# A change to a kernel

A Trainium2 kernel in raw Bass. Each change is traced through the code before it is run; then its result is given, and at the end why.

## The inputs

The reference program's inputs, by name, type and shape:

~~~text
r_bottom_output: float32 [2048, 128]
ids: int32 [2048, 26]
tbl_0: float32 [1000, 128]
tbl_1: float32 [1250, 128]
tbl_2: float32 [1250, 128]
tbl_3: float32 [1250, 128]
tbl_4: float32 [1250, 128]
tbl_5: float32 [1000, 128]
tbl_6: float32 [1250, 128]
tbl_7: float32 [1000, 128]
tbl_8: float32 [1250, 128]
tbl_9: float32 [125000, 128]
tbl_10: float32 [12500, 128]
tbl_11: float32 [1000, 128]
tbl_12: float32 [1250, 128]
tbl_13: float32 [1000, 128]
tbl_14: float32 [1000, 128]
tbl_15: float32 [1000, 128]
tbl_16: float32 [12500, 128]
tbl_17: float32 [1250, 128]
tbl_18: float32 [1000, 128]
tbl_19: float32 [12500, 128]
tbl_20: float32 [1250, 128]
tbl_21: float32 [12500, 128]
tbl_22: float32 [1250, 128]
tbl_23: float32 [1000, 128]
tbl_24: float32 [12500, 128]
tbl_25: float32 [1000, 128]
W_top1: float32 [479, 512]
b_top1: float32 [512]
W_top2: float32 [512, 256]
b_top2: float32 [256]
W_top3: float32 [256, 1]
~~~

## The kernel

This version passes the check below.

~~~python
from contextlib import ExitStack
import numpy as np
import concourse.bass as bass
from concourse import mybir
F32 = mybir.dt.float32
F16 = mybir.dt.float16
BF16 = mybir.dt.bfloat16
I32 = mybir.dt.int32
ALU = mybir.AluOpType
ACT = mybir.ActivationFunctionType
P = 128
BATCH = 2048
D = 128
NTAB = 26
NF = NTAB + 1
FP = 32
TILES = BATCH // P
TB = 2
BLOCKS = TILES // TB
NB = TB * P
S = 4
Q = P // S
QB = TB * Q
UQ = 16
UNITS = Q // UQ
K = (NF - 1) // 2
FC = 9
PC = FC * K
NC = NF // FC
GW = NF + K
H1, H2 = 512, 256
V = 1000
VP = 125
VC = V // VP
SPLIT = 3
ONEHOT = [0, 5, 7, 11, 13, 14, 15]
X = len(ONEHOT)
GATHERED = [f for f in range(NTAB) if f not in ONEHOT]
NG = len(GATHERED)
ORDER = [0] + [f + 1 for f in GATHERED] + [f + 1 for f in ONEHOT]
def cut(total, sizes):
    out, at = [], 0
    for n in sizes:
        out.append(range(at, at + n))
        at += n
    assert at == total
    return out
ROWS = cut(NG + 1, [4] * 4 + [3, 1])
PICKS = [range(NG + 1 + r.start, NG + 1 + r.stop) for r in cut(X, [2, 2, X - 4])]
NR = len(ROWS)
STEPS = [("pick", 0, 0), ("gram", 1, 0), ("rows", 0, 0), ("gram", 1, 1), ("rows", 0, 1), ("pick", 0, 1),
         ("rows", 0, 2), ("pick", 0, 2), ("rows", 0, 3), ("pick", 1, 0), ("rows", 0, 4), ("rows", 0, 5),
         ("pick", 1, 1), ("gram", 0, 0), ("rows", 1, 0), ("gram", 0, 1), ("rows", 1, 1), ("dense", 1),
         ("rows", 1, 2), ("pick", 1, 2), ("rows", 1, 3), ("dense", 2), ("rows", 1, 4), ("rows", 1, 5), ("dense", 3)]
GROUP_AT = {step: n for n, step in enumerate(s for s in STEPS if s[0] in ("pick", "rows"))}
GROUPS = len(GROUP_AT)
RING = 3
assert GROUPS % RING == 0
ROWS_END = [GROUP_AT["rows", t, NR - 1] + 1 for t in range(TB)]
PICKS_END = [max(GROUP_AT["pick", t, g] for g in range(len(PICKS))) + 1 for t in range(TB)]
TILE_START = [min(n for s, n in GROUP_AT.items() if s[1] == t) for t in range(TB)]
TILE_END = [max(n for s, n in GROUP_AT.items() if s[1] == t) + 1 for t in range(TB)]
MLP = 7
def pair_rows():
    rows = []
    for f in range(NF):
        for k in range(1, K + 1):
            a, b = sorted((ORDER[f], ORDER[(f + k) % NF]))
            rows.append(a * NF - a * (a + 1) // 2 + b - a - 1)
    return rows
def wait(eng, sem, value):
    if isinstance(value, int) and value <= 0:
        return
    eng.wait_ge(sem, value)
def tower(nc, bottom, idx_rows, idx_cols, tables, w1p, w1b, b1, w2, b2, w3, consts, out):
    with ExitStack() as ctx:
        def sb(name, shape, dt=F32):
            return ctx.enter_context(nc.sbuf_tensor(name, shape, dt))
        def sem(name):
            return ctx.enter_context(nc.semaphore(name))
        const = sb("const", [P, P + VC])
        ident = const[:, 0:P]
        w1p_sb = sb("w1p_sb", [PC, NC, H1])
        w1b_sb = sb("w1b_sb", [P, H1])
        w2_sb = sb("w2_sb", [P, H1 // P, H2])
        w3_sb = sb("w3_sb", [P, H2 // P])
        b1_sb = sb("b1_sb", [P, H1 // P])
        b2_sb = sb("b2_sb", [P, H2 // P])
        parts = sb("parts", [VP, X, SPLIT, VC, D], BF16)
        raw = [sb(f"raw{n}", [VP, VC, D]) for n in range(2)]
        idx = [sb(f"idx{t}", [P, NG], I32) for t in range(TB)]
        rows = [sb(f"rows{t}", [P, NG + 1, D]) for t in range(TB)]
        ids32 = [sb(f"ids32_{t}", [P, X * P], I32) for t in range(TB)]
        ids16 = [sb(f"ids16_{t}", [P, X * P], F16) for t in range(TB)]
        onehot = [sb(f"onehot{t}", [VP, VC, X * P], BF16) for t in range(TB)]
        feat = [sb(f"feat{t}", [P, Q, S, FP]) for t in range(TB)]
        gram = sb("gram", [P, NF, QB])
        pairs = sb("pairs", [PC, NC, S, QB])
        botT = sb("botT", [P, S, TB, Q])
        h1 = sb("h1", [P, H1 // P, NB])
        h2 = sb("h2", [P, H2 // P, NB])
        y = sb("y", [1, BLOCKS, NB])
        scratch = nc.dram_tensor("scratch", (BLOCKS, P, GW, QB), F32, kind="Internal").ap()
        turn_ps = ctx.enter_context(nc.psum_tensor("turn_ps", [P, RING, 4, P], F32))
        gram_ps = ctx.enter_context(nc.psum_tensor("gram_ps", [P, 2, 512], F32))
        mlp_ps = ctx.enter_context(nc.psum_tensor("mlp_ps", [P, 2, 2, NB], F32))
        const_in = sem("const_in")
        weights_in = sem("weights_in")
        raw_in = [sem(f"raw_in{n}") for n in range(2)]
        split = sem("split")
        part_lo = sem("part_lo")
        pad_zero = sem("pad_zero")
        idx_in = [sem(f"idx_in{t}") for t in range(TB)]
        bottom_in = [sem(f"bottom_in{t}") for t in range(TB)]
        ids_in = [sem(f"ids_in{t}") for t in range(TB)]
        gathered = [[sem(f"gathered{t}_{k}") for k in range(len(ROWS))] for t in range(TB)]
        tile_open = sem("tile_open")
        group_done = sem("group_done")
        group_out = sem("group_out")
        ids_fp16 = sem("ids_fp16")
        onehot_done = sem("onehot_done")
        unit_done = sem("unit_done")
        unit_out = sem("unit_out")
        gram_stored = sem("gram_stored")
        pairs_in = [sem(f"pairs_in{c}") for c in range(NC)]
        bot_done = sem("bot_done")
        mlp_done = sem("mlp_done")
        mlp_out = sem("mlp_out")
        y_stored = sem("y_stored")
        block = ctx.enter_context(nc.Block())
        @block.sync
        def _(sp):
            def load_ids(b, t):
                T = TB * b + t
                wait(sp, ids_fp16, T - 1)
                sp.dma_start(ids32[t][:, :], idx_cols[T].to_broadcast((P, X * P))).then_inc(ids_in[t], 16)
            def load_tile(b, t):
                T = TB * b + t
                wait(sp, group_done, GROUPS * (b - 1) + ROWS_END[t])
                sp.dma_start(idx[t][:, :], idx_rows[T]).then_inc(idx_in[t], 16)
                sp.dma_start(rows[t][:, 0, :], bottom[T]).then_inc(bottom_in[t], 16)
            def store_gram(b):
                sp.wait_ge(unit_out, TB * UNITS * (b + 1))
                sp.dma_start(scratch[b, :, 0:NF, :], gram[:, :, :]).then_inc(gram_stored, 16)
                sp.dma_start(scratch[b, :, NF:GW, :], gram[:, 0:K, :]).then_inc(gram_stored, 16)
            def load_pairs(b):
                sp.wait_ge(gram_stored, 2 * 16 * (b + 1))
                sp.wait_ge(bot_done, b + 1)
                for c in range(NC):
                    for s in range(S):
                        flat = scratch[b, s * FP:(s + 1) * FP, :, :].rearrange("f g q -> (f g) q")
                        at = FC * c * (GW + 1) + 1
                        src = flat[at:at + FC * (GW + 1), :].rearrange("(f g) n -> f g n", g=GW + 1)[:, 0:K, :]
                        sp.dma_start(pairs[:, c, s, :], src).then_inc(pairs_in[c], 16)
            def store_y(first, end):
                sp.wait_ge(mlp_out, MLP * end)
                sp.dma_start(out[:, first:end, :], y[:, first:end, :]).then_inc(y_stored, 16)
            def load_raw(x):
                wait(sp, part_lo, x - 1)
                sp.dma_start(raw[x % 2][:, :, :], tables[ONEHOT[x]].rearrange("(c p) d -> p c d", p=VP))\
                    .then_inc(raw_in[x % 2], 16)
            load_tile(0, 0)
            load_ids(0, 0)
            sp.dma_start(const[:, :], consts).then_inc(const_in, 16)
            load_raw(0)
            load_raw(1)
            load_tile(0, 1)
            load_ids(0, 1)
            for x in range(2, X):
                load_raw(x)
            for dst, src in ((w1p_sb, w1p), (w1b_sb, w1b), (w2_sb, w2), (w3_sb, w3), (b1_sb, b1), (b2_sb, b2)):
                sp.dma_start(dst[:], src).then_inc(weights_in, 16)
            load_ids(1, 0)
            load_tile(1, 0)
            with sp.Fori(1, BLOCKS - 1) as i:
                load_ids(i, 1)
                load_tile(i, 1)
                store_gram(i - 1)
                load_ids(i + 1, 0)
                load_pairs(i - 1)
                load_tile(i + 1, 0)
            load_ids(BLOCKS - 1, 1)
            load_tile(BLOCKS - 1, 1)
            store_gram(BLOCKS - 2)
            load_pairs(BLOCKS - 2)
            store_gram(BLOCKS - 1)
            load_pairs(BLOCKS - 1)
            store_y(0, BLOCKS - 1)
            store_y(BLOCKS - 1, BLOCKS)
            sp.wait_ge(y_stored, 16 * 2)
        @block.gpsimd
        def _(pool):
            def gather_tile(b, t):
                pool.wait_ge(idx_in[t], 16 * (b + 1))
                wait(pool, group_done, GROUPS * (b - 1) + ROWS_END[t])
                pool.sem_inc(tile_open, 1)
                for k, group in enumerate(ROWS):
                    for j in group:
                        if j == 0:
                            continue
                        pool.indirect_dma_start(
                            rows[t][:, j, :], None, tables[GATHERED[j - 1]],
                            bass.IndirectOffsetOnAxis(ap=idx[t][:, j - 1:j], axis=0)).then_inc(gathered[t][k], 16)
            for t in range(TB):
                gather_tile(0, t)
            with pool.Fori(1, BLOCKS) as i:
                for t in range(TB):
                    gather_tile(i, t)
        @block.tensor
        def _(pe):
            def group_slot(b, n):
                wait(pe, group_out, GROUPS * b + n - RING + 1)
            def turn_rows(b, t, k):
                n = GROUP_AT["rows", t, k]
                group_slot(b, n)
                if k == 0:
                    pe.wait_ge(bottom_in[t], 16 * (b + 1))
                loads = len([j for j in ROWS[k] if j])
                pe.wait_ge(gathered[t][k], 16 * loads * (b + 1))
                for a, j in enumerate(ROWS[k]):
                    last = pe.transpose(turn_ps[:, n % RING, a, :], rows[t][:, j, :], ident)
                last.then_inc(group_done, 1)
            def pick_rows(b, t, g):
                n = GROUP_AT["pick", t, g]
                group_slot(b, n)
                pe.wait_ge(onehot_done, TB * b + t + 1)
                for a, j in enumerate(PICKS[g]):
                    x = j - NG - 1
                    if isinstance(b, int) and t == 0:
                        pe.wait_ge(part_lo, x + 1)
                    for c in range(VC):
                        for m in range(SPLIT):
                            last = pe.matmul(turn_ps[:, n % RING, a, :], parts[:, x, m, c, :],
                                             onehot[t][:, c, x * P:(x + 1) * P],
                                             start=(c == 0 and m == 0), stop=(c == VC - 1 and m == SPLIT - 1))
                last.then_inc(group_done, 1)
            def gram_unit(b, t, u):
                T = TB * b + t
                if u == 0:
                    pe.wait_ge(group_out, GROUPS * b + TILE_END[t])
                wait(pe, unit_out, UNITS * T + u - 1)
                for r in range(UQ):
                    for s in range(S):
                        last = pe.matmul(gram_ps[s * FP:(s + 1) * FP, u % 2, r * NF:(r + 1) * NF],
                                         feat[t][:, u * UQ + r, s, :], feat[t][:, u * UQ + r, s, 0:NF],
                                         start=(r == 0), stop=True, skip_group_check=True)
                last.then_inc(unit_done, 1)
            def dense(b, layer):
                if layer == 1:
                    pe.wait_ge(bot_done, b + 1)
                    if isinstance(b, int) and b == 0:
                        pe.wait_ge(weights_in, 16 * 6)
                    for j in range(4):
                        pe.matmul(mlp_ps[:, j // 2, j % 2, :], w1b_sb[:, j * P:(j + 1) * P],
                                  botT[:, :, :, :].rearrange("d s t q -> d (s t q)"),
                                  start=(j % 2 == 0), stop=False, skip_group_check=True)
                    for c in range(NC):
                        pe.wait_ge(pairs_in[c], 16 * S * (b + 1))
                        for j in range(4):
                            last = pe.matmul(mlp_ps[:, j // 2, j % 2, :], w1p_sb[:, c, j * P:(j + 1) * P],
                                             pairs[:, c, :, :].rearrange("p s q -> p (s q)"),
                                             start=False, stop=(c == NC - 1), skip_group_check=True)
                            if c == NC - 1:
                                last.then_inc(mlp_done, 1)
                elif layer == 2:
                    for j in range(2):
                        for c in range(4):
                            if j == 0:
                                pe.wait_ge(mlp_out, MLP * b + max(2, c + 1))
                            last = pe.matmul(mlp_ps[:, j, 0, :], w2_sb[:, c, j * P:(j + 1) * P], h1[:, c, :],
                                             start=(c == 0), stop=(c == 3))
                        last.then_inc(mlp_done, 1)
                else:
                    for c in range(2):
                        pe.wait_ge(mlp_out, MLP * b + 5 + c)
                        last = pe.matmul(mlp_ps[0:1, 0, 0, :], w3_sb[:, c:c + 1], h2[:, c, :],
                                         start=(c == 0), stop=(c == 1))
                    last.then_inc(mlp_done, 1)
            def block_steps(b):
                for step in STEPS:
                    if step[0] == "pick":
                        pick_rows(b, *step[1:])
                    elif step[0] == "rows":
                        turn_rows(b, *step[1:])
                    elif step[0] == "gram" and step[1] == 0:
                        gram_unit(b, 0, step[2])
                    elif isinstance(b, int) and b == 0:
                        continue
                    elif step[0] == "gram":
                        gram_unit(b - 1, 1, step[2])
                    else:
                        dense(b - 1, step[1])
            pe.wait_ge(const_in, 16)
            pe.wait_ge(pad_zero, TB)
            block_steps(0)
            with pe.Fori(1, BLOCKS) as i:
                block_steps(i)
            for u in range(UNITS):
                gram_unit(BLOCKS - 1, 1, u)
            for layer in (1, 2, 3):
                dense(BLOCKS - 1, layer)
        @block.scalar
        def _(act):
            def group_copy(b, kind, t, k):
                n = GROUP_AT[kind, t, k]
                group = ROWS[k] if kind == "rows" else PICKS[k]
                act.wait_ge(group_done, GROUPS * b + n + 1)
                if n == TILE_START[t]:
                    wait(act, unit_done, UNITS * (TB * (b - 1) + t + 1))
                    wait(act, bot_done, b)
                act.activation(feat[t][:, :, :, group.start:group.stop].rearrange("d q s f -> d f s q"),
                               turn_ps[:, n % RING, 0:len(group), :].rearrange("d f (s q) -> d f s q", s=S),
                               ACT.Copy).then_inc(group_out, 1)
            def bottom_copy(b):
                act.wait_ge(group_out, GROUPS * (b + 1))
                for t in range(TB):
                    last = act.activation(botT[:, :, t, :], feat[t][:, :, :, 0].rearrange("d q s -> d s q"), ACT.Copy)
                last.then_inc(bot_done, 1)
            def dense_copy(b, layer):
                for j in {1: range(4), 2: range(4, 6), 3: range(6, 7)}[layer]:
                    act.wait_ge(mlp_done, MLP * b + (j // 2 * 2 + 2 if layer == 1 else j + 1))
                    if layer == 1:
                        last = act.activation(h1[:, j, :], mlp_ps[:, j // 2, j % 2, :], ACT.Relu,
                                              bias=b1_sb[:, j:j + 1])
                    elif layer == 2:
                        last = act.activation(h2[:, j - 4, :], mlp_ps[:, j - 4, 0, :], ACT.Relu,
                                              bias=b2_sb[:, j - 4:j - 3])
                    else:
                        last = act.activation(y[0:1, b, :].rearrange("p (t s q) -> p s t q", s=S, t=TB),
                                              mlp_ps[0:1, 0, 0, :].rearrange("p (s t q) -> p s t q", s=S, t=TB),
                                              ACT.Copy)
                    last.then_inc(mlp_out, 1)
            def block_steps(b):
                for step in STEPS:
                    if step[0] in ("pick", "rows"):
                        group_copy(b, *step)
                    elif step[0] == "dense" and not (isinstance(b, int) and b == 0):
                        dense_copy(b - 1, step[1])
                bottom_copy(b)
            block_steps(0)
            act.wait_ge(weights_in, 16 * 6)
            with act.Fori(1, BLOCKS) as i:
                block_steps(i)
            for layer in (1, 2, 3):
                dense_copy(BLOCKS - 1, layer)
        @block.vector
        def _(dve):
            def onehots(b, t):
                dve.wait_ge(ids_in[t], 16 * (b + 1))
                dve.tensor_copy(ids16[t][:, :], ids32[t][:, :]).then_inc(ids_fp16, 1)
                dve.wait_ge(ids_fp16, TB * b + t + 1)
                wait(dve, group_done, GROUPS * (b - 1) + PICKS_END[t])
                for c in range(VC):
                    last = dve.tensor_scalar(onehot[t][:, c, :], ids16[t][0:VP, :], const[0:VP, P + c:P + c + 1],
                                             None, ALU.is_equal)
                last.then_inc(onehot_done, 1)
            def gram_copy(T, t):
                if t == 0:
                    wait(dve, gram_stored, 16 * T)
                for u in range(UNITS):
                    dve.wait_ge(unit_done, UNITS * T + u + 1)
                    at = t * Q + u * UQ
                    dve.tensor_copy(gram[:, :, at:at + UQ].rearrange("p g q -> p q g"),
                                    gram_ps[:, u % 2, 0:UQ * NF].rearrange("p (q g) -> p q g", g=NF))\
                       .then_inc(unit_out, 1)
            for t in range(TB):
                dve.memset(feat[t][:, :, :, NF:FP], 0.0).then_inc(pad_zero, 1)
            dve.wait_ge(const_in, 16)
            onehots(0, 0)
            for x in range(X):
                whole = raw[x % 2]
                dve.wait_ge(raw_in[x % 2], 16 * (x // 2 + 1))
                dve.tensor_copy(parts[:, x, 0, :, :], whole[:, :, :]).then_inc(split, 1)
                dve.wait_ge(split, 3 * x + 1)
                dve.tensor_tensor(whole[:, :, :], whole[:, :, :], parts[:, x, 0, :, :], ALU.subtract)\
                   .then_inc(split, 1)
                dve.wait_ge(split, 3 * x + 2)
                dve.tensor_copy(parts[:, x, 1, :, :], whole[:, :, :]).then_inc(split, 1)
                dve.wait_ge(split, 3 * x + 3)
                dve.tensor_tensor(parts[:, x, 2, :, :], whole[:, :, :], parts[:, x, 1, :, :], ALU.subtract)\
                   .then_inc(part_lo, 1)
            onehots(0, 1)
            gram_copy(0, 0)
            with dve.Fori(1, BLOCKS) as i:
                onehots(i, 0)
                gram_copy(2 * i - 1, 1)
                onehots(i, 1)
                gram_copy(2 * i, 0)
            gram_copy(TILES - 1, 1)
def kernel(**inputs):
    import concourse.bacc as bacc
    from concourse.bass_utils import run_bass_kernel_spmd
    nc = bacc.Bacc("TRN2", target_bir_lowering=False, num_devices=1)
    arrays = {}
    def given(name, a):
        a = np.ascontiguousarray(a)
        arrays[name] = a
        return nc.dram_tensor(name, a.shape, mybir.dt.from_np(a.dtype), kind="ExternalInput").ap()
    ids = np.asarray(inputs["ids"])
    w1 = np.asarray(inputs["W_top1"])
    npairs = NF * K
    bottom = given("bottom", np.asarray(inputs["r_bottom_output"]).reshape(TILES, P, D))
    idx_rows = given("idx_rows", ids[:, GATHERED].reshape(TILES, P, NG))
    idx_cols = given("idx_cols", ids[:, ONEHOT].reshape(TILES, P, X).transpose(0, 2, 1).reshape(TILES, 1, X * P))
    tables = [given(f"tbl_{f}", inputs[f"tbl_{f}"]) for f in range(NTAB)]
    w1p = given("w1p", w1[pair_rows()].reshape(NC, PC, H1).transpose(1, 0, 2))
    w1b = given("w1b", w1[npairs:])
    b1 = given("b1", np.asarray(inputs["b_top1"]).reshape(H1 // P, P).T)
    w2 = given("w2", np.asarray(inputs["W_top2"]).reshape(H1 // P, P, H2).transpose(1, 0, 2))
    b2 = given("b2", np.asarray(inputs["b_top2"]).reshape(H2 // P, P).T)
    w3 = given("w3", np.asarray(inputs["W_top3"]).reshape(H2 // P, P).T)
    consts = np.zeros((P, P + VC), np.float32)
    consts[:, 0:P] = np.eye(P)
    consts[:, P:] = np.arange(P)[:, None] + VP * np.arange(VC)[None, :]
    consts = given("consts", consts)
    out = nc.dram_tensor("out", (1, BLOCKS, NB), F32, kind="ExternalOutput").ap()
    tower(nc, bottom, idx_rows, idx_cols, tables, w1p, w1b, b1, w2, b2, w3, consts, out)
    r = run_bass_kernel_spmd(nc, [arrays], core_ids=[0])
    return r.results[0]["out"].reshape(BATCH, 1)
~~~

## The check

Each version is built for the chip and then run in the instruction-level simulator with its race detector on. The run must end, and the outputs must be finite and agree with the reference within bounds. A version can fail by a data race, a semaphore race, a deadlock, NaN or inf, wrong values, a read of memory that it has not written, or a refusal by the build. The simulator fills memory that was never written with NaN and refuses most reads of bytes that still belong to an earlier tile.

## Change 1, to the kernel above

~~~diff
--- before.py
+++ after.py
@@ -33,34 +33,44 @@
 VP = 125
 VC = V // VP
 SPLIT = 3
-ONEHOT = [0, 5, 7, 11, 13, 14, 15]
-X = len(ONEHOT)
-GATHERED = [f for f in range(NTAB) if f not in ONEHOT]
-NG = len(GATHERED)
-ORDER = [0] + [f + 1 for f in GATHERED] + [f + 1 for f in ONEHOT]
-def cut(total, sizes):
-    out, at = [], 0
+PICKABLE = [0, 5, 7, 11, 13, 14, 15]
+TABLE_AT = [f for f in range(NTAB) if f not in PICKABLE] + PICKABLE
+X = len(PICKABLE)
+X0 = NF - X
+FIRST_PICK = [X0 + 1, X0]
+ORDER = [0] + [f + 1 for f in TABLE_AT]
+def cut(start, sizes, end):
+    out = []
     for n in sizes:
-        out.append(range(at, at + n))
-        at += n
-    assert at == total
+        out.append(range(start, start + n))
+        start += n
+    assert start == end
     return out
-ROWS = cut(NG + 1, [4] * 4 + [3, 1])
-PICKS = [range(NG + 1 + r.start, NG + 1 + r.stop) for r in cut(X, [2, 2, X - 4])]
-NR = len(ROWS)
+ROWS = [cut(0, [4, 4, 4, 4, 4, 1], FIRST_PICK[0]), cut(0, [4, 4, 4, 4, 3, 1], FIRST_PICK[1])]
+PICKS = [cut(FIRST_PICK[0], [2, 2, 2], NF), cut(FIRST_PICK[1], [3, 2, 2], NF)]
+NR, NP = 6, 3
+CUT_ORDER = list(range(1, X)) + [0]
 STEPS = [("pick", 0, 0), ("gram", 1, 0), ("rows", 0, 0), ("gram", 1, 1), ("rows", 0, 1), ("pick", 0, 1),
          ("rows", 0, 2), ("pick", 0, 2), ("rows", 0, 3), ("pick", 1, 0), ("rows", 0, 4), ("rows", 0, 5),
          ("pick", 1, 1), ("gram", 0, 0), ("rows", 1, 0), ("gram", 0, 1), ("rows", 1, 1), ("dense", 1),
          ("rows", 1, 2), ("pick", 1, 2), ("rows", 1, 3), ("dense", 2), ("rows", 1, 4), ("rows", 1, 5), ("dense", 3)]
+LAST_STEPS = [("pick", 0, 0), ("gram", 1, 0), ("rows", 0, 0), ("gram", 1, 1), ("rows", 0, 1), ("pick", 0, 1),
+              ("rows", 0, 2), ("pick", 0, 2), ("rows", 0, 3), ("pick", 1, 0), ("rows", 0, 4), ("rows", 0, 5),
+              ("pick", 1, 1), ("gram", 0, 0), ("gram", 0, 1), ("rows", 1, 0), ("rows", 1, 1), ("dense", 1),
+              ("bottom", 0), ("rows", 1, 2), ("pick", 1, 2), ("dense", 2), ("rows", 1, 3), ("dense", 3),
+              ("dense", 1, 0), ("rows", 1, 4), ("dense", 2, 0), ("dense", 3, 0), ("rows", 1, 5)]
 GROUP_AT = {step: n for n, step in enumerate(s for s in STEPS if s[0] in ("pick", "rows"))}
 GROUPS = len(GROUP_AT)
 RING = 3
 assert GROUPS % RING == 0
+assert list(GROUP_AT) == [s for s in LAST_STEPS if s[0] in ("pick", "rows")]
 ROWS_END = [GROUP_AT["rows", t, NR - 1] + 1 for t in range(TB)]
-PICKS_END = [max(GROUP_AT["pick", t, g] for g in range(len(PICKS))) + 1 for t in range(TB)]
+PICKS_END = [max(GROUP_AT["pick", t, g] for g in range(NP)) + 1 for t in range(TB)]
 TILE_START = [min(n for s, n in GROUP_AT.items() if s[1] == t) for t in range(TB)]
 TILE_END = [max(n for s, n in GROUP_AT.items() if s[1] == t) + 1 for t in range(TB)]
 MLP = 7
+RUNS = BLOCKS + 1
+SP_SAMPLES, POOL_SAMPLES = range(0, 3), range(3, S)
 def pair_rows():
     rows = []
     for f in range(NF):
@@ -88,19 +98,23 @@
         b2_sb = sb("b2_sb", [P, H2 // P])
         parts = sb("parts", [VP, X, SPLIT, VC, D], BF16)
         raw = [sb(f"raw{n}", [VP, VC, D]) for n in range(2)]
-        idx = [sb(f"idx{t}", [P, NG], I32) for t in range(TB)]
-        rows = [sb(f"rows{t}", [P, NG + 1, D]) for t in range(TB)]
+        idx = [sb(f"idx{t}", [P, FIRST_PICK[0] - 1], I32) for t in range(TB)]
+        rows = [sb(f"rows{t}", [P, FIRST_PICK[t], D]) for t in range(TB)]
         ids32 = [sb(f"ids32_{t}", [P, X * P], I32) for t in range(TB)]
         ids16 = [sb(f"ids16_{t}", [P, X * P], F16) for t in range(TB)]
         onehot = [sb(f"onehot{t}", [VP, VC, X * P], BF16) for t in range(TB)]
         feat = [sb(f"feat{t}", [P, Q, S, FP]) for t in range(TB)]
         gram = sb("gram", [P, NF, QB])
+        gram_last = gram[:, :, :].rearrange("p g q -> p (g q)").rearrange("p (t g q) -> p t g q", t=TB, g=NF)
         pairs = sb("pairs", [PC, NC, S, QB])
+        pairs_last = pairs[:, :, :, :].rearrange("p c s q -> p (c s q)")\
+            .rearrange("p (t c s q) -> p t c s q", t=TB, c=NC, s=S)
         botT = sb("botT", [P, S, TB, Q])
         h1 = sb("h1", [P, H1 // P, NB])
         h2 = sb("h2", [P, H2 // P, NB])
         y = sb("y", [1, BLOCKS, NB])
-        scratch = nc.dram_tensor("scratch", (BLOCKS, P, GW, QB), F32, kind="Internal").ap()
+        scratch = nc.dram_tensor("scratch", (BLOCKS - 1, P, GW, QB), F32, kind="Internal").ap()
+        scratch_last = nc.dram_tensor("scratch_last", (TB, P, GW, Q), F32, kind="Internal").ap()
         turn_ps = ctx.enter_context(nc.psum_tensor("turn_ps", [P, RING, 4, P], F32))
         gram_ps = ctx.enter_context(nc.psum_tensor("gram_ps", [P, 2, 512], F32))
         mlp_ps = ctx.enter_context(nc.psum_tensor("mlp_ps", [P, 2, 2, NB], F32))
@@ -113,7 +127,7 @@
         idx_in = [sem(f"idx_in{t}") for t in range(TB)]
         bottom_in = [sem(f"bottom_in{t}") for t in range(TB)]
         ids_in = [sem(f"ids_in{t}") for t in range(TB)]
-        gathered = [[sem(f"gathered{t}_{k}") for k in range(len(ROWS))] for t in range(TB)]
+        gathered = [[sem(f"gathered{t}_{k}") for k in range(NR)] for t in range(TB)]
         tile_open = sem("tile_open")
         group_done = sem("group_done")
         group_out = sem("group_out")
@@ -123,11 +137,16 @@
         unit_out = sem("unit_out")
         gram_stored = sem("gram_stored")
         pairs_in = [sem(f"pairs_in{c}") for c in range(NC)]
+        pairs_in_pool = [sem(f"pairs_in_pool{c}") for c in range(NC)]
         bot_done = sem("bot_done")
         mlp_done = sem("mlp_done")
         mlp_out = sem("mlp_out")
         y_stored = sem("y_stored")
         block = ctx.enter_context(nc.Block())
+        def pair_rows_of(scratch_of, c, s):
+            flat = scratch_of[s * FP:(s + 1) * FP, :, :].rearrange("f g q -> (f g) q")
+            at = FC * c * (GW + 1) + 1
+            return flat[at:at + FC * (GW + 1), :].rearrange("(f g) n -> f g n", g=GW + 1)[:, 0:K, :]
         @block.sync
         def _(sp):
             def load_ids(b, t):
@@ -139,26 +158,27 @@
                 wait(sp, group_done, GROUPS * (b - 1) + ROWS_END[t])
                 sp.dma_start(idx[t][:, :], idx_rows[T]).then_inc(idx_in[t], 16)
                 sp.dma_start(rows[t][:, 0, :], bottom[T]).then_inc(bottom_in[t], 16)
-            def store_gram(b):
-                sp.wait_ge(unit_out, TB * UNITS * (b + 1))
-                sp.dma_start(scratch[b, :, 0:NF, :], gram[:, :, :]).then_inc(gram_stored, 16)
-                sp.dma_start(scratch[b, :, NF:GW, :], gram[:, 0:K, :]).then_inc(gram_stored, 16)
-            def load_pairs(b):
-                sp.wait_ge(gram_stored, 2 * 16 * (b + 1))
-                sp.wait_ge(bot_done, b + 1)
+            def store_gram(units, gram_of, scratch_of):
+                sp.wait_ge(unit_out, units)
+                sp.dma_start(scratch_of[:, 0:NF, :], gram_of).then_inc(gram_stored, 16)
+                sp.dma_start(scratch_of[:, NF:GW, :], gram_of[:, 0:K, :]).then_inc(gram_stored, 16)
+            def load_pairs(run, pairs_of, scratch_of, samples=range(S)):
+                sp.wait_ge(gram_stored, 2 * 16 * (run + 1))
+                sp.wait_ge(bot_done, min(run, BLOCKS - 1) + 1 if isinstance(run, int) else run + 1)
                 for c in range(NC):
-                    for s in range(S):
-                        flat = scratch[b, s * FP:(s + 1) * FP, :, :].rearrange("f g q -> (f g) q")
-                        at = FC * c * (GW + 1) + 1
-                        src = flat[at:at + FC * (GW + 1), :].rearrange("(f g) n -> f g n", g=GW + 1)[:, 0:K, :]
-                        sp.dma_start(pairs[:, c, s, :], src).then_inc(pairs_in[c], 16)
-            def store_y(first, end):
-                sp.wait_ge(mlp_out, MLP * end)
-                sp.dma_start(out[:, first:end, :], y[:, first:end, :]).then_inc(y_stored, 16)
-            def load_raw(x):
-                wait(sp, part_lo, x - 1)
-                sp.dma_start(raw[x % 2][:, :, :], tables[ONEHOT[x]].rearrange("(c p) d -> p c d", p=VP))\
-                    .then_inc(raw_in[x % 2], 16)
+                    for s in samples:
+                        sp.dma_start(pairs_of(c, s), pair_rows_of(scratch_of, c, s)).then_inc(pairs_in[c], 16)
+            def store_block(b):
+                store_gram(TB * UNITS * (b + 1), gram[:, :, :], scratch[b])
+            def load_block(b):
+                load_pairs(b, lambda c, s: pairs[:, c, s, :], scratch[b])
+            def store_y(blocks, samples, runs):
+                sp.wait_ge(mlp_out, MLP * runs)
+                sp.dma_start(out[:, blocks, samples], y[:, blocks, samples]).then_inc(y_stored, 16)
+            def load_raw(n):
+                wait(sp, part_lo, n - 1)
+                sp.dma_start(raw[n % 2][:, :, :], tables[PICKABLE[CUT_ORDER[n]]].rearrange("(c p) d -> p c d", p=VP))\
+                    .then_inc(raw_in[n % 2], 16)
             load_tile(0, 0)
             load_ids(0, 0)
             sp.dma_start(const[:, :], consts).then_inc(const_in, 16)
@@ -166,8 +186,8 @@
             load_raw(1)
             load_tile(0, 1)
             load_ids(0, 1)
-            for x in range(2, X):
-                load_raw(x)
+            for n in range(2, X):
+                load_raw(n)
             for dst, src in ((w1p_sb, w1p), (w1b_sb, w1b), (w2_sb, w2), (w3_sb, w3), (b1_sb, b1), (b2_sb, b2)):
                 sp.dma_start(dst[:], src).then_inc(weights_in, 16)
             load_ids(1, 0)
@@ -175,37 +195,46 @@
             with sp.Fori(1, BLOCKS - 1) as i:
                 load_ids(i, 1)
                 load_tile(i, 1)
-                store_gram(i - 1)
+                store_block(i - 1)
                 load_ids(i + 1, 0)
-                load_pairs(i - 1)
+                load_block(i - 1)
                 load_tile(i + 1, 0)
             load_ids(BLOCKS - 1, 1)
             load_tile(BLOCKS - 1, 1)
-            store_gram(BLOCKS - 2)
-            load_pairs(BLOCKS - 2)
-            store_gram(BLOCKS - 1)
-            load_pairs(BLOCKS - 1)
-            store_y(0, BLOCKS - 1)
-            store_y(BLOCKS - 1, BLOCKS)
-            sp.wait_ge(y_stored, 16 * 2)
+            store_block(BLOCKS - 2)
+            load_block(BLOCKS - 2)
+            for t in range(TB):
+                store_gram(TB * UNITS * (BLOCKS - 1) + UNITS * (t + 1), gram_last[:, t, :, :], scratch_last[t])
+                load_pairs(BLOCKS - 1 + t, lambda c, s: pairs_last[:, t, c, s, :], scratch_last[t],
+                           range(S) if t == 0 else SP_SAMPLES)
+            store_y(slice(0, BLOCKS - 1), slice(0, NB), BLOCKS - 1)
+            store_y(slice(BLOCKS - 1, BLOCKS), slice(0, P), BLOCKS)
+            store_y(slice(BLOCKS - 1, BLOCKS), slice(P, NB), RUNS)
+            sp.wait_ge(y_stored, 16 * 3)
         @block.gpsimd
         def _(pool):
             def gather_tile(b, t):
                 pool.wait_ge(idx_in[t], 16 * (b + 1))
                 wait(pool, group_done, GROUPS * (b - 1) + ROWS_END[t])
                 pool.sem_inc(tile_open, 1)
-                for k, group in enumerate(ROWS):
+                for k, group in enumerate(ROWS[t]):
                     for j in group:
                         if j == 0:
                             continue
                         pool.indirect_dma_start(
-                            rows[t][:, j, :], None, tables[GATHERED[j - 1]],
+                            rows[t][:, j, :], None, tables[TABLE_AT[j - 1]],
                             bass.IndirectOffsetOnAxis(ap=idx[t][:, j - 1:j], axis=0)).then_inc(gathered[t][k], 16)
             for t in range(TB):
                 gather_tile(0, t)
             with pool.Fori(1, BLOCKS) as i:
                 for t in range(TB):
                     gather_tile(i, t)
+            pool.wait_ge(gram_stored, 2 * 16 * RUNS)
+            pool.wait_ge(bot_done, BLOCKS)
+            for c in range(NC):
+                for s in POOL_SAMPLES:
+                    pool.dma_start(pairs_last[:, TB - 1, c, s, :], pair_rows_of(scratch_last[TB - 1], c, s))\
+                        .then_inc(pairs_in_pool[c], 16)
         @block.tensor
         def _(pe):
             def group_slot(b, n):
@@ -215,19 +244,19 @@
                 group_slot(b, n)
                 if k == 0:
                     pe.wait_ge(bottom_in[t], 16 * (b + 1))
-                loads = len([j for j in ROWS[k] if j])
+                loads = len([j for j in ROWS[t][k] if j])
                 pe.wait_ge(gathered[t][k], 16 * loads * (b + 1))
-                for a, j in enumerate(ROWS[k]):
+                for a, j in enumerate(ROWS[t][k]):
                     last = pe.transpose(turn_ps[:, n % RING, a, :], rows[t][:, j, :], ident)
                 last.then_inc(group_done, 1)
             def pick_rows(b, t, g):
                 n = GROUP_AT["pick", t, g]
                 group_slot(b, n)
                 pe.wait_ge(onehot_done, TB * b + t + 1)
-                for a, j in enumerate(PICKS[g]):
-                    x = j - NG - 1
-                    if isinstance(b, int) and t == 0:
-                        pe.wait_ge(part_lo, x + 1)
+                for a, j in enumerate(PICKS[t][g]):
+                    x = j - X0
+                    if isinstance(b, int) and b == 0:
+                        pe.wait_ge(part_lo, CUT_ORDER.index(x) + 1)
                     for c in range(VC):
                         for m in range(SPLIT):
                             last = pe.matmul(turn_ps[:, n % RING, a, :], parts[:, x, m, c, :],
@@ -245,20 +274,25 @@
                                          feat[t][:, u * UQ + r, s, :], feat[t][:, u * UQ + r, s, 0:NF],
                                          start=(r == 0), stop=True, skip_group_check=True)
                 last.then_inc(unit_done, 1)
-            def dense(b, layer):
+            def dense(run, layer, t=None):
+                n = NB if t is None else P
                 if layer == 1:
-                    pe.wait_ge(bot_done, b + 1)
-                    if isinstance(b, int) and b == 0:
+                    pe.wait_ge(bot_done, run + 1)
+                    if isinstance(run, int) and run == 0:
                         pe.wait_ge(weights_in, 16 * 6)
+                    bot = botT[:, :, :, :].rearrange("d s t q -> d (s t q)") if t is None else botT[:, :, t, :]
                     for j in range(4):
-                        pe.matmul(mlp_ps[:, j // 2, j % 2, :], w1b_sb[:, j * P:(j + 1) * P],
-                                  botT[:, :, :, :].rearrange("d s t q -> d (s t q)"),
+                        pe.matmul(mlp_ps[:, j // 2, j % 2, 0:n], w1b_sb[:, j * P:(j + 1) * P], bot,
                                   start=(j % 2 == 0), stop=False, skip_group_check=True)
                     for c in range(NC):
-                        pe.wait_ge(pairs_in[c], 16 * S * (b + 1))
+                        samples = len(SP_SAMPLES) if t == TB - 1 else S
+                        pe.wait_ge(pairs_in[c], 16 * S * run + 16 * samples)
+                        if t == TB - 1:
+                            pe.wait_ge(pairs_in_pool[c], 16 * len(POOL_SAMPLES))
+                        chunk = pairs[:, c, :, :] if t is None else pairs_last[:, t, c, :, :]
                         for j in range(4):
-                            last = pe.matmul(mlp_ps[:, j // 2, j % 2, :], w1p_sb[:, c, j * P:(j + 1) * P],
-                                             pairs[:, c, :, :].rearrange("p s q -> p (s q)"),
+                            last = pe.matmul(mlp_ps[:, j // 2, j % 2, 0:n], w1p_sb[:, c, j * P:(j + 1) * P],
+                                             chunk.rearrange("p s q -> p (s q)"),
                                              start=False, stop=(c == NC - 1), skip_group_check=True)
                             if c == NC - 1:
                                 last.then_inc(mlp_done, 1)
@@ -266,44 +300,51 @@
                     for j in range(2):
                         for c in range(4):
                             if j == 0:
-                                pe.wait_ge(mlp_out, MLP * b + max(2, c + 1))
-                            last = pe.matmul(mlp_ps[:, j, 0, :], w2_sb[:, c, j * P:(j + 1) * P], h1[:, c, :],
+                                pe.wait_ge(mlp_out, MLP * run + max(2, c + 1))
+                            last = pe.matmul(mlp_ps[:, j, 0, 0:n], w2_sb[:, c, j * P:(j + 1) * P], h1[:, c, 0:n],
                                              start=(c == 0), stop=(c == 3))
                         last.then_inc(mlp_done, 1)
                 else:
                     for c in range(2):
-                        pe.wait_ge(mlp_out, MLP * b + 5 + c)
-                        last = pe.matmul(mlp_ps[0:1, 0, 0, :], w3_sb[:, c:c + 1], h2[:, c, :],
+                        pe.wait_ge(mlp_out, MLP * run + 5 + c)
+                        last = pe.matmul(mlp_ps[0:1, 0, 0, 0:n], w3_sb[:, c:c + 1], h2[:, c, 0:n],
                                          start=(c == 0), stop=(c == 1))
                     last.then_inc(mlp_done, 1)
-            def block_steps(b):
-                for step in STEPS:
-                    if step[0] == "pick":
-                        pick_rows(b, *step[1:])
-                    elif step[0] == "rows":
-                        turn_rows(b, *step[1:])
-                    elif step[0] == "gram" and step[1] == 0:
-                        gram_unit(b, 0, step[2])
-                    elif isinstance(b, int) and b == 0:
-                        continue
-                    elif step[0] == "gram":
-                        gram_unit(b - 1, 1, step[2])
-                    else:
-                        dense(b - 1, step[1])
+            def first_block():
+                for kind, *step in STEPS:
+                    if kind == "pick":
+                        pick_rows(0, *step)
+                    elif kind == "rows":
+                        turn_rows(0, *step)
+                    elif kind == "gram" and step[0] == 0:
+                        gram_unit(0, *step)
+            def block_steps(b, steps):
+                for kind, *step in steps:
+                    if kind == "pick":
+                        pick_rows(b, *step)
+                    elif kind == "rows":
+                        turn_rows(b, *step)
+                    elif kind == "gram":
+                        gram_unit(b - step[0], *step)
+                    elif kind == "dense" and len(step) == 1:
+                        dense(b - 1, *step)
+                    elif kind == "dense":
+                        dense(b, *step)
             pe.wait_ge(const_in, 16)
             pe.wait_ge(pad_zero, TB)
-            block_steps(0)
-            with pe.Fori(1, BLOCKS) as i:
-                block_steps(i)
+            first_block()
+            with pe.Fori(1, BLOCKS - 1) as i:
+                block_steps(i, STEPS)
+            block_steps(BLOCKS - 1, LAST_STEPS)
             for u in range(UNITS):
                 gram_unit(BLOCKS - 1, 1, u)
             for layer in (1, 2, 3):
-                dense(BLOCKS - 1, layer)
+                dense(RUNS - 1, layer, 1)
         @block.scalar
         def _(act):
             def group_copy(b, kind, t, k):
                 n = GROUP_AT[kind, t, k]
-                group = ROWS[k] if kind == "rows" else PICKS[k]
+                group = ROWS[t][k] if kind == "rows" else PICKS[t][k]
                 act.wait_ge(group_done, GROUPS * b + n + 1)
                 if n == TILE_START[t]:
                     wait(act, unit_done, UNITS * (TB * (b - 1) + t + 1))
@@ -311,38 +352,52 @@
                 act.activation(feat[t][:, :, :, group.start:group.stop].rearrange("d q s f -> d f s q"),
                                turn_ps[:, n % RING, 0:len(group), :].rearrange("d f (s q) -> d f s q", s=S),
                                ACT.Copy).then_inc(group_out, 1)
-            def bottom_copy(b):
-                act.wait_ge(group_out, GROUPS * (b + 1))
-                for t in range(TB):
+            def bottom_copy(run, groups, tiles):
+                act.wait_ge(group_out, groups)
+                for t in tiles:
                     last = act.activation(botT[:, :, t, :], feat[t][:, :, :, 0].rearrange("d q s -> d s q"), ACT.Copy)
                 last.then_inc(bot_done, 1)
-            def dense_copy(b, layer):
+            def dense_copy(run, layer, t=None):
+                n = NB if t is None else P
                 for j in {1: range(4), 2: range(4, 6), 3: range(6, 7)}[layer]:
-                    act.wait_ge(mlp_done, MLP * b + (j // 2 * 2 + 2 if layer == 1 else j + 1))
+                    act.wait_ge(mlp_done, MLP * run + (j // 2 * 2 + 2 if layer == 1 else j + 1))
                     if layer == 1:
-                        last = act.activation(h1[:, j, :], mlp_ps[:, j // 2, j % 2, :], ACT.Relu,
+                        last = act.activation(h1[:, j, 0:n], mlp_ps[:, j // 2, j % 2, 0:n], ACT.Relu,
                                               bias=b1_sb[:, j:j + 1])
                     elif layer == 2:
-                        last = act.activation(h2[:, j - 4, :], mlp_ps[:, j - 4, 0, :], ACT.Relu,
+                        last = act.activation(h2[:, j - 4, 0:n], mlp_ps[:, j - 4, 0, 0:n], ACT.Relu,
                                               bias=b2_sb[:, j - 4:j - 3])
-                    else:
-                        last = act.activation(y[0:1, b, :].rearrange("p (t s q) -> p s t q", s=S, t=TB),
+                    elif t is None:
+                        last = act.activation(y[0:1, run, :].rearrange("p (t s q) -> p s t q", s=S, t=TB),
                                               mlp_ps[0:1, 0, 0, :].rearrange("p (s t q) -> p s t q", s=S, t=TB),
                                               ACT.Copy)
+                    else:
+                        last = act.activation(y[0:1, BLOCKS - 1, t * P:(t + 1) * P], mlp_ps[0:1, 0, 0, 0:P], ACT.Copy)
                     last.then_inc(mlp_out, 1)
-            def block_steps(b):
-                for step in STEPS:
-                    if step[0] in ("pick", "rows"):
-                        group_copy(b, *step)
-                    elif step[0] == "dense" and not (isinstance(b, int) and b == 0):
-                        dense_copy(b - 1, step[1])
-                bottom_copy(b)
-            block_steps(0)
+            def first_block():
+                for kind, *step in STEPS:
+                    if kind in ("pick", "rows"):
+                        group_copy(0, kind, *step)
+                bottom_copy(0, GROUPS, range(TB))
+            def block_steps(b, steps):
+                for kind, *step in steps:
+                    if kind in ("pick", "rows"):
+                        group_copy(b, kind, *step)
+                    elif kind == "dense" and len(step) == 1:
+                        dense_copy(b - 1, *step)
+                    elif kind == "dense":
+                        dense_copy(b, *step)
+                    elif kind == "bottom":
+                        bottom_copy(b, GROUPS * b + TILE_END[0], (0,))
+            first_block()
             act.wait_ge(weights_in, 16 * 6)
-            with act.Fori(1, BLOCKS) as i:
-                block_steps(i)
+            with act.Fori(1, BLOCKS - 1) as i:
+                block_steps(i, STEPS)
+                bottom_copy(i, GROUPS * (i + 1), range(TB))
+            block_steps(BLOCKS - 1, LAST_STEPS)
+            bottom_copy(RUNS - 1, GROUPS * BLOCKS, (1,))
             for layer in (1, 2, 3):
-                dense_copy(BLOCKS - 1, layer)
+                dense_copy(RUNS - 1, layer, 1)
         @block.vector
         def _(dve):
             def onehots(b, t):
@@ -350,43 +405,47 @@
                 dve.tensor_copy(ids16[t][:, :], ids32[t][:, :]).then_inc(ids_fp16, 1)
                 dve.wait_ge(ids_fp16, TB * b + t + 1)
                 wait(dve, group_done, GROUPS * (b - 1) + PICKS_END[t])
+                cols = slice((FIRST_PICK[t] - X0) * P, X * P)
                 for c in range(VC):
-                    last = dve.tensor_scalar(onehot[t][:, c, :], ids16[t][0:VP, :], const[0:VP, P + c:P + c + 1],
+                    last = dve.tensor_scalar(onehot[t][:, c, cols], ids16[t][0:VP, cols], const[0:VP, P + c:P + c + 1],
                                              None, ALU.is_equal)
                 last.then_inc(onehot_done, 1)
-            def gram_copy(T, t):
+            def gram_copy(T, t, gram_of):
                 if t == 0:
                     wait(dve, gram_stored, 16 * T)
                 for u in range(UNITS):
                     dve.wait_ge(unit_done, UNITS * T + u + 1)
-                    at = t * Q + u * UQ
-                    dve.tensor_copy(gram[:, :, at:at + UQ].rearrange("p g q -> p q g"),
+                    dve.tensor_copy(gram_of[:, :, u * UQ:(u + 1) * UQ].rearrange("p g q -> p q g"),
                                     gram_ps[:, u % 2, 0:UQ * NF].rearrange("p (q g) -> p q g", g=NF))\
                        .then_inc(unit_out, 1)
             for t in range(TB):
                 dve.memset(feat[t][:, :, :, NF:FP], 0.0).then_inc(pad_zero, 1)
             dve.wait_ge(const_in, 16)
             onehots(0, 0)
-            for x in range(X):
-                whole = raw[x % 2]
-                dve.wait_ge(raw_in[x % 2], 16 * (x // 2 + 1))
+            for n, x in enumerate(CUT_ORDER):
+                whole = raw[n % 2]
+                dve.wait_ge(raw_in[n % 2], 16 * (n // 2 + 1))
                 dve.tensor_copy(parts[:, x, 0, :, :], whole[:, :, :]).then_inc(split, 1)
-                dve.wait_ge(split, 3 * x + 1)
+                dve.wait_ge(split, 3 * n + 1)
                 dve.tensor_tensor(whole[:, :, :], whole[:, :, :], parts[:, x, 0, :, :], ALU.subtract)\
                    .then_inc(split, 1)
-                dve.wait_ge(split, 3 * x + 2)
+                dve.wait_ge(split, 3 * n + 2)
                 dve.tensor_copy(parts[:, x, 1, :, :], whole[:, :, :]).then_inc(split, 1)
-                dve.wait_ge(split, 3 * x + 3)
+                dve.wait_ge(split, 3 * n + 3)
                 dve.tensor_tensor(parts[:, x, 2, :, :], whole[:, :, :], parts[:, x, 1, :, :], ALU.subtract)\
                    .then_inc(part_lo, 1)
             onehots(0, 1)
-            gram_copy(0, 0)
-            with dve.Fori(1, BLOCKS) as i:
+            gram_copy(0, 0, gram[:, :, 0:Q])
+            with dve.Fori(1, BLOCKS - 1) as i:
                 onehots(i, 0)
-                gram_copy(2 * i - 1, 1)
+                gram_copy(2 * i - 1, 1, gram[:, :, Q:QB])
                 onehots(i, 1)
-                gram_copy(2 * i, 0)
-            gram_copy(TILES - 1, 1)
+                gram_copy(2 * i, 0, gram[:, :, 0:Q])
+            onehots(BLOCKS - 1, 0)
+            gram_copy(TILES - 3, 1, gram[:, :, Q:QB])
+            onehots(BLOCKS - 1, 1)
+            for t in range(TB):
+                gram_copy(TILES - TB + t, t, gram_last[:, t, :, :])
 def kernel(**inputs):
     import concourse.bacc as bacc
     from concourse.bass_utils import run_bass_kernel_spmd
@@ -400,8 +459,8 @@
     w1 = np.asarray(inputs["W_top1"])
     npairs = NF * K
     bottom = given("bottom", np.asarray(inputs["r_bottom_output"]).reshape(TILES, P, D))
-    idx_rows = given("idx_rows", ids[:, GATHERED].reshape(TILES, P, NG))
-    idx_cols = given("idx_cols", ids[:, ONEHOT].reshape(TILES, P, X).transpose(0, 2, 1).reshape(TILES, 1, X * P))
+    idx_rows = given("idx_rows", ids[:, TABLE_AT[:FIRST_PICK[0] - 1]].reshape(TILES, P, FIRST_PICK[0] - 1))
+    idx_cols = given("idx_cols", ids[:, PICKABLE].reshape(TILES, P, X).transpose(0, 2, 1).reshape(TILES, 1, X * P))
     tables = [given(f"tbl_{f}", inputs[f"tbl_{f}"]) for f in range(NTAB)]
     w1p = given("w1p", w1[pair_rows()].reshape(NC, PC, H1).transpose(1, 0, 2))
     w1b = given("w1b", w1[npairs:])
~~~

### Trace

1. Hunks in order.
- Constants: `PICKABLE`, `TABLE_AT`, `X0 = 20`, `FIRST_PICK = [21, 20]`, per-tile `ROWS`/`PICKS`, `CUT_ORDER = [1..6, 0]`, `LAST_STEPS`, `RUNS = 9`, sample ranges.
- Buffers: `idx` [P,20], `rows[0]` 21 wide, views `gram_last` and `pairs_last`, `scratch` 7 blocks, new `scratch_last`.
- Semaphores: `pairs_in_pool`.
- Sync: parameterised stores and loads, split last block, three `store_y`.
- Pool: tile-0 gathers 20 tables; tail loads of sample 3.
- Tensor: per-tile groups, `dense(run, layer, t)`, peeled last block.
- Scalar: `bottom_copy`, `dense_copy` with t.
- Vector: `cols` slices, `CUT_ORDER` order, `gram_last` targets.
- Host: `idx_rows` of 20 columns.

2. Shapes. NTAB=26, 19 non-pickable tables, so TABLE_AT[19] is table 0 (x=0). ROWS[0] sums 21, ROWS[1] sums 20; PICKS[0] covers 21..27 (sum 6), PICKS[1] covers 20..27 (sum 7). All groups hold at most 4. For tile 0, x = j-20 runs 1..6; for tile 1, 0..6. Feature 20 is table 0 either way, and ORDER is unchanged from the old order, so `pair_rows` holds. `idx_rows` has 20 columns, `idx` 20 columns, both tiles loaded whole. Tile 1 uses j up to 19, columns 0..18.

3. One-hot columns. Tile 0 has cols 128..896; picks read x*P with x≥1, all written. Tile 1 starts at 0. `ids16[t][0:VP, cols]` is fully written by the copy. The fp16 slice starts at 256 bytes, aligned.

4. Cutting order. `load_raw(n)` uses raw[n%2] with wait part_lo ≥ n-1, so buffer n-2 is spent. DVE reads it in order n. PE waits `CUT_ORDER.index(x)+1` for both tiles of block 0: x=0 needs 7. Tile 1's x=0 waits for 7 in pick (1,0), which also needs onehot_done 2, reached after all cuts. Does ACT or PE hold something DVE needs for the cuts? The cuts need only raw_in, and SP's loads 2..6 wait on part_lo only. SP's `load_ids(0,1)` waits ids_fp16 ≥ 0, skipped. It closes.

5. LAST_STEPS on PE. The pick/rows order equals GROUP_AT order, asserted. Count: picks 6 plus rows 12 gives GROUPS=18, divisible by 3. Indices: pick00=0, rows00=1, rows01=2, pick01=3, rows02=4, pick02=5, rows03=6, pick10=7, rows04=8, rows05=9, pick11=10, rows10=11, rows11=12, rows12=13, pick12=14, rows13=15, rows14=16, rows15=17. TILE_END[0]=10.

6. UNITS=2. gram_unit(b,0,u): waits group_out ≥ 18b+10. At ("gram",0,1) T=14: unit_out ≥ 28+0=28; fed by DVE's gram_copy(13,1) to 28. Order of PE: gram(1,0) calls `gram_unit(b - step[0], *step)` = (6,1,0), gram (0,0) = (7,0,0). Correct.

7. dense(b-1=6) in the last block: pairs_in ≥ 16*4*6+64 = 448, from SP `load_block(6)`, seven blocks of 4 loads. dense(7, layer, 0): bot_done ≥ 8, pairs_in ≥ 512. dense(8, layer, 1): bot_done ≥ 9, pairs_in ≥ 512+48, pool 16. SP for t=1 issues samples 0..2, Pool sample 3. Counts agree.

8. botT at ("bottom",0): ACT `bottom_copy(7, 18*7+10, (0,))` overwrites botT[:, :, 0, :], which dense(6) layer 1 reads. In ACT order bottom follows `dense_copy(6,1)`, whose wait is mlp_done ≥ 42+4 =46, incremented by the last layer-1 matmuls of dense(6). PE completes in order, so botT readers are done. bottom for tile 1 comes after `dense_copy(7,*)`, and dense(7) read only t=0. `botT[:, :, t, :]` as a moving operand is [128, S, Q], 2 free dims, against a 2-D output of 128 columns. The builder must accept differing free shapes with equal counts: other lines pair differing forms too, namely `feat` slices only of equal rank. The output is [P,128] and the operand [P,4,32]; whether the builder demands a shape match is not printed, and element count suffices for the matmul stream. `gram_unit`'s outputs are plain 2-D. Uncertain, small.

9. ACT copy of y with t: flat 128 of (s q) to y[t*128..]. Order in y is (t s q); regular blocks write t,s,q from s,t,q. Consistent; botT t slice is (s,q) and pairs_last is (s,q). Sample index within tile is s*Q+q, since `turn_ps` is split "(s q)". Good.

10. feat overwritten? bottom_copy of tile 0 reads feat[0] column 0 at block 7, never rewritten. In the loop `group_copy` at TILE_START waits `bot_done ≥ b`, for b=7: 7, met by block 6. For t=1 in block 7, TILE_START[1]=7, before bottom: 7 still. Fine. Visibility of feat for bottom: group_out ≥ 136, met by ACT's own completed increments.

11. ACT/PE deadlock in LAST_STEPS. PE: dense 1 (run 6) layer 1, rows12 (13), pick12 (14), dense 2, rows13, dense 3, dense(7,1,0), rows14, dense(7,2,0), dense(7,3,0), rows15. ACT: dense_copy 1, bottom, copies 13, 14, dense_copy 2, 15, dense_copy 3, dense_copy(7,1), 16, ... Same order; bottom needs group_out 136, long past. PE dense(7,1,0) needs pairs_in 512, from SP: unit_out ≥ 4*7+2=30, then store, load. unit_out 30 needs DVE gram_copy(14,0,gram_last), which waits gram_stored ≥ 16*14=224.

12. gram_stored: block b contributes 32; blocks 0..6 give 224, from store_block(6). store_block(6) waits unit_out ≥ 28, from gram_copy(13). Closes. gram_copy(15, 1) has no gram_stored wait; gram_last[:,1] is the upper half of gram's flat bytes, and the 224 wait precedes on DVE; it is disjoint from half 0. gram_last flat: 27*64=1728 = 2*27*32. Disjoint from the t=0 store being read. SP `load_pairs(run=7)` waits gram_stored 256, run 8 waits 288. store t=1 waits unit_out 32. Could the run-7 wait of 256 be filled by others? SP issues t=1 stores after; run-6 wait 224 likewise precedes. Single program order, fine.

13. pairs overwrite. pairs_last t=0 spans flat bytes of 3*4*32=384 elements of 768, overlapping old `pairs` c=0 whole (256) and c=1 half. load_pairs(7) waits bot_done ≥ min(7,7)+1=8. Old scheme's bot_done ≥ b+1 shows dense(b-1) layer 1 done: bottom_copy(b) followed dense_copy(b-1,1). Now bot_done 8 comes after dense_copy(6,1). dense(6) readers are done. Run 8: wait bot_done ≥ 8 and pairs_last t=1, flat 384..768, old readers dense(6) done too. Disjoint from t=0. Sound. Write-after-write with load_block(6): dense(6) waited pairs_in 448, so those landed. Yes.

14. Does the SP tail's pairs_in increments race with pairs waits? PE dense(6) waits 448 on pairs_in[c]; run-7 increments come after bot_done 8, after dense(6). But dense(7) waits ≥ 512 while run 8's loads, ordered by gram_stored 288 and bot_done ≥ 8 only, can add up to 48 to the same `pairs_in[c]`. Is run 8 ordered after dense(7,1,0)'s wait? gram_stored 288 needs unit_out 32, i.e. gram_copy(15), i.e. gram_unit(7,1,u), which PE issues after the whole LAST_STEPS, dense(7,1,0) included.

15. That chain: `for u in range(UNITS): gram_unit(BLOCKS - 1, 1, u)` follows in PE order; PE waits in order, so the 512 wait passed before. No semaphore race.

16. mlp_ps and h1 reuse between run 6, 7, 8. dense(7,1,0) writes banks 0 and 1 with start at j even; prior readers: layer-3 ACT copy of run 6 on bank 0 (`mlp_ps[0:1,0,0]`). In the loop, dense(b,1) relied on intervening group waits: group_out implies ACT has passed dense_copy 3. In LAST_STEPS, `("dense", 3)` is followed immediately by `("dense", 1, 0)`.

17. Does any wait in dense(7,1,0) cover mlp_out ≥ 49? Its first waits are `pe.wait_ge(bot_done, run + 1)` = 8, set by ("bottom",0) before dense_copy(6,2), then the w1b matmuls at j=0 with start into bank 0, before any pairs_in wait. Between PE's layer-3 matmul and this matmul there is no wait on ACT's layer-3 copy. The last ACT evidence is mlp_out ≥ 42+6=48 inside dense(6,3), the h2 copy. So the write of mlp_ps[:,0,0,0:128] is unordered with the ACT read of mlp_ps[0:1,0,0,:]. On PE they sit back to back; ACT must first see mlp_done.

18. Check the same at run 7 to 8: dense(7,3,0), rows15 waits group_out 18*7+17-2=141, i.e. group index 14 out, which ACT did before dense_copy(7,3). gram_unit(7,1,0) then waits group_out 144, i.e. rows15's copy, after dense_copy(7,3) in ACT order. ACT is strict FIFO, and bot_done 9 follows as well. Covered there.

19. In-loop: dense 3 of block b-1 ends STEPS; next pass's gram and group slots wait group_out well beyond. In the first-to-last hop, dense(5,3) at the end of loop is covered likewise. Layer 3 to 1 at step 17 alone lacks a wait.

20. Other places: Pool tail waits 288 and bot_done 8; reads scratch_last after store. Pool DMA writes P=117 rows of [13,32], distinct from SP's samples. y store 7 waits mlp_out 49; then 56, 63: fine.

21. Weighing. Step 17's missing edge is certain on every schedule: a TensorE write with start and a ScalarE read of one PSUM bank and the same bytes, ordered by nothing, and the Trainium skill's PSUM page makes such a same-bank pair a collision. The race detector should report it in the last block. Steps 8 and 14 carry only small doubt about builder and semaphore rules. The forecast is a data race on `mlp_ps` bank 0.

Verdict before the run: it fails with a data race (chance of passing: 7 in 100).

### Result

The version failed with a data race.

~~~text
PsumBankConflict: PSUM bank conflict (core 0): Activation READ(mlp_ps) and the earlier PE WRITE(mlp_ps) both use PSUM bank 5, partitions 0-31, and nothing orders them: the earlier instruction is PE instruction #4931 and engine Activation is only synchronized with PE instructions through #4922.
Prior Instruction I-2556 :  PE Matmult wait:S[pairs_in1]>=512 out=[dt.float32@mlp_ps_set:[[1024, 128], [1, 128]]] in=[dt.float32@pairs_set+128:[[768, 117], [1, 128]], dt.float32@w1p_sb_set+512:[[1536, 117], [1, 128]]] start_tensor_calc=False stop_tensor_calc=False tile_size=(128, 128) tile_position=(0, 0) 
Current Instruction I-2988 : ACT Activation wait:S[mlp_done]>=49 out=[dt.float32@y_set+1536:[[2048, 1], [32, 4], [128, 2], [1, 32]]] in=[dt.float32@mlp_ps_set:[[1024, 1], [1, 256]], 0, 1, 0] func=ActivationFunctionType.Copy  update:S[mlp_out]++1
~~~

## Trying a fix

Step 17 found it. PE #4922 ends run 6's layer 3; #4931, after four `w1b_sb` and four c = 0 matmuls, is `dense(7, 1, 0)` at c = 1, j = 0. Activation's copy waits `mlp_done` >= 49 and reads bank 5. PE needs `mlp_out` >= 49.

~~~diff
--- before.py
+++ after.py
@@ -279,4 +279,6 @@
                 if layer == 1:
                     pe.wait_ge(bot_done, run + 1)
+                    if t is not None:
+                        pe.wait_ge(mlp_out, MLP * run)
                     if isinstance(run, int) and run == 0:
                         pe.wait_ge(weights_in, 16 * 6)
~~~

The count 49 arrives only after `dense_copy(6, 3)`, which needs nothing from run 7's matmuls, so no cycle forms. The same line makes run 8 wait for 56, already reached by then. Both banks' earlier readers are counted, because ScalarE copies them in order. Looped runs keep their waits through `group_out`. What remains is a fault in the last block's rearranged `pairs`, `gram` or `botT` that the first stop hid; their counts agree on paper. Chance of passing: 88 in 100.

The patched version passed the check.

The run confirms that this wait cures the fault and that the order closes without a deadlock; the patched version was not run on a chip. The wait stands before all four `w1b_sb` matmuls, although only j = 0 and 1 write the bank that run 6's layer-3 copy reads, and PE takes its matmuls in order, so j = 2 and 3 wait too; to leave them free of the wait, the code would have to issue them before it. Nothing else of the change is lost, and the code shows no second place to mend.

## Why change 1 failed

The deciding rule is that two engines may not use one PSUM bank and quadrant with nothing ordering them; it is in the message and on the Trainium skill's PSUM page. In the kernel before the change `bottom_copy(b)` stood after every `dense_copy(b - 1, ...)`, so the `bot_done` wait of layer 1 covered the layer-3 read too. By that page a chip would be harmed by an overlap: error 1004 and wrong reads. Even without overlap `y` could receive overwritten sums.

The trace in hindsight. Step 17 decided it: bank 0 of `mlp_ps` is the message's bank 5, and `mlp_out` reaching only 48 and the early `bot_done`, which the message does not print, follow from the code and agree with it; steps 16 and 19 place it correctly.

Step 20 is false in "P=117 rows of [13,32]": each Pool load writes `pairs_last[:, TB - 1, c, s, :]`, which is 117 partitions of 32 elements; the source is 9 by 13 by 32.

Step 8 left open whether the builder takes `botT[:, :, t, :]` against a flat output. The build accepted it, since the failing run passed those matmuls. The precedent step 8 gives for differing forms is false by its own words, since the `feat` slices it names are of equal rank. Step 14's doubt was closed in step 15, and the pass of the patched version agrees for the checker. The trace named no second fault, and the patched version showed none.

To carry over. When a change moves a semaphore increment earlier on its engine, as this peeled last iteration does, check which accesses that increment used to cover and no longer does. Then check that another engine's next write of the bytes they read, or its next use of their PSUM bank and quadrant, with `start` or without, still waits for them.
